# Layernormed, adjacency-masked softmax attention over graph nodes with a residual add

A Trainium2 kernel in raw Bass, and a series of changes to it. Each change is traced through the code, then its result is given.

The kernel walks 48 row tiles of 128 rows against 6144 nodes: PE makes scores in six 1024-column chunks, Vector masks them into `probs`, Scalar exponentiates, and PE transposes and multiplies with the node features into `ps_o`. SP loads each tile's adjacency as three 2048-column chunks into `adj_i`, and Pool converts each into the single-buffered `absent`, which `mask` subtracts from scores prescaled by 2^-64. `absent_done` counts conversions (three a tile), `adj_in[c]` counts loads of chunk c in sixteens, and `taken` counts Vector's `relu_h` and `mask` instructions, plus one `memset` near the end. A prologue prepares the node tables and tile 0's masked scores, then `step` runs twelve turns per tile while the next tile's scores and masks are interleaved. All ordering between engines, and between dependent instructions of one engine other than PE's in-order matmuls, comes from semaphores.

## The reference

~~~python
import numpy as np
import jax
import jax.numpy as jnp
def _softmax(x, axis=-1):
    return jax.nn.softmax(x, axis=axis)
def _gelu(x):
    return jax.nn.gelu(x, approximate=True)
def _silu(x):
    return jax.nn.silu(x)
def _sigmoid(x):
    return jax.nn.sigmoid(x)
def _layernorm(x, axis=-1, eps=1e-05):
    m = jnp.mean(x, axis=axis, keepdims=True)
    v = jnp.var(x, axis=axis, keepdims=True)
    return (x - m) / jnp.sqrt(v + eps)
def _scatter_add(tgt, idx, src, axis=0):
    return tgt.at[idx].add(src)
def _segment_sum(src, seg, n):
    return jax.ops.segment_sum(src, seg, n)
kernel_name = 'mk_adj_preln_d1_adj_r2_42ec4a'
def setup_inputs(seed: int=0):
    np.random.seed(seed)
    _w = jnp.asarray
    def _rec_inputs():
        import jax
        import jax.numpy as jnp
        _gk = jax.random.key(seed)
        x = -0.001003 + 1 * jax.random.normal(jax.random.fold_in(_gk, 1), (6144, 128), jnp.float32)
        _a = jax.random.bernoulli(jax.random.fold_in(_gk, 2), 0.000651042, (6144, 6144))
        adj = _a.astype(jnp.int32)
        return (x, adj)
    x, adj = _rec_inputs()
    def _L0_gnn_setup():
        import jax, jax.numpy as jnp
        import numpy as np
        M = 6144
        N = 6144
        D = 128
        TEMPERATURE = 0.07
        NEG_PAD = jnp.float32(-2 ** 32 + 1)
        key = jax.random.key(seed)
        k1, k2, k3, k4 = jax.random.split(key, 4)
        xx_anchor = jax.random.normal(k1, (M, D), dtype=jnp.float32)
        inp = jax.random.normal(k2, (N, D), dtype=jnp.float32)
        adj = (jax.random.uniform(k3, (M, N)) < 0.002).astype(jnp.int32)
        limit = jnp.sqrt(6.0 / (D + D)).astype(jnp.float32)
        weight = jax.random.uniform(k4, (D, D), minval=-limit, maxval=limit, dtype=jnp.float32)
        return {'xx_anchor': xx_anchor, 'input': inp, 'adj': adj, 'weight': weight}
    _L0_gnn_all = _L0_gnn_setup()
    _L0_gnn_in = {k: v for k, v in _L0_gnn_all.items() if k in ('input', 'weight')}
    del _L0_gnn_all
    return {'x': x, 'adj': adj, 'L0_gnn_input': _L0_gnn_in['input'], 'L0_gnn_weight': _L0_gnn_in['weight']}
def reference(x, adj, L0_gnn_input, L0_gnn_weight):
    import jax
    import jax.numpy as jnp
    def _L0_gnn_ref(xx_anchor, input, adj, weight):
        import jax, jax.numpy as jnp
        import numpy as np
        M = 6144
        N = 6144
        D = 128
        TEMPERATURE = 0.07
        NEG_PAD = jnp.float32(-2 ** 32 + 1)
        anchor_adj = jnp.einsum('md,de,ne->mn', xx_anchor, weight, input)
        scores = jnp.where(adj > 0, anchor_adj, NEG_PAD)
        atten = jax.nn.softmax(scores / TEMPERATURE, axis=1)
        return atten @ input
    h = jnp.maximum(_layernorm(x, axis=-1), 0.0)
    x = x + _L0_gnn_ref(h, L0_gnn_input, adj, L0_gnn_weight)
    return x
_drawn_inputs = setup_inputs
def setup_inputs(seed=0):
    import zlib
    import numpy as np
    out = dict(_drawn_inputs(seed))
    spreads = {}
    factors = {}
    for name, (base, spread) in spreads.items():
        noise = np.random.default_rng([zlib.crc32(name.encode()), seed]).standard_normal(out[name].shape)
        drawn = base * np.exp(spread * noise) if base else spread * noise
        out[name] = jnp.asarray(drawn.astype(out[name].dtype))
    for name, factor in factors.items():
        out[name] = (out[name] * factor).astype(out[name].dtype)
    return out
~~~

## The kernel

This version passes the check below.

~~~python
import concourse.bass as bass
from concourse import mybir
from contextlib import ExitStack
def gnn_masked_attention_kernel(
    nc: bass.Bass,
    x: bass.AP,
    adj: bass.AP,
    nodes: bass.AP,
    weight: bass.AP,
    out: bass.AP,
):
    fp32 = mybir.dt.float32
    fp32r = mybir.dt.float32r
    bf16 = mybir.dt.bfloat16
    fp16 = mybir.dt.float16
    int32 = mybir.dt.int32
    ALU = mybir.AluOpType
    ACT = mybir.ActivationFunctionType
    AX = mybir.AxisListType
    M, D = x.shape
    N = nodes.shape[0]
    P = 128
    TILES = M // P
    BLOCKS = N // P
    TURN = 512
    TURNS = N // TURN
    PER_TURN = TURN // P
    SCORE = 1024
    SCORES = N // SCORE
    CONV = 2048
    CONVS = N // CONV
    PER_CONV = CONV // SCORE
    PER_EXP = SCORE // TURN
    PARTS = 4
    PART = BLOCKS // PARTS
    PART_TURNS = TURNS // PARTS
    EXPONENT = 0xFF << 23
    NODES_TOP = 14
    LEAST_FIELD = 16
    EPS = 1e-5
    SMALL = 2.0 ** -64
    EXP_SCALE = 2.0 ** 64 / 0.07
    LOWEST = -3.0e38
    AHEAD = 2
    BANKS = 3
    S_AT = {0: 1, 2: 2, 3: 3, 5: 4, 6: 5}
    H_AT = 4
    E_EARLY = (0, 1)
    E_LATE = {1: 2, 3: 3, 5: 4, 7: 5}
    adj_v = adj.rearrange("(t p) n -> t p n", p=P)
    x_v = x.rearrange("(t p) d -> t p d", p=P)
    out_v = out.rearrange("(t p) d -> t p d", p=P)
    nodes_v = nodes.rearrange("(b p) d -> p b d", p=P)
    ctx = ExitStack()
    with ctx:
        def sb(name, shape, dt):
            return ctx.enter_context(nc.sbuf_tensor(name, shape, dt))
        def pb(name, shape, dt):
            return ctx.enter_context(nc.psum_tensor(name, shape, dt))
        def sem(name):
            return ctx.enter_context(nc.semaphore(name))
        yT_hi = sb("yT_hi", [P, N], fp32r)
        yT_lo = sb("yT_lo", [P, N], fp32r)
        v = sb("v", [P, BLOCKS, 2, D], fp16)
        nodes_raw = sb("nodes_raw", [P, BLOCKS, D], fp32)
        probs = sb("probs", [P, 2, N], fp32)
        adj_i = sb("adj_i", [P, CONVS, CONV], int32)
        absent = sb("absent", [P, CONVS, CONV], bf16)
        pT_hi = sb("pT_hi", [P, BANKS, TURN], fp16)
        pT_lo = sb("pT_lo", [P, BANKS, TURN], fp16)
        hT = sb("hT", [P, 2, P], fp32)
        hT_hi = sb("hT_hi", [P, 2, P], fp32r)
        hT_lo = sb("hT_lo", [P, 2, P], fp32r)
        h = sb("h", [P, 2, D], fp32)
        x_ln = sb("x_ln", [P, 2, D], fp32)
        x_res = sb("x_res", [P, 2, D], fp32)
        fin_a = sb("fin_a", [P, 2, D], fp32)
        fin = sb("fin", [P, 2, D], fp32)
        ident = sb("ident", [P, P], fp32)
        w = sb("w", [P, D], fp32)
        wT = sb("wT", [P, D], fp32)
        minus_half = sb("minus_half", [P, 1], fp32)
        stats = sb("stats", [P, 2, 6], fp32)
        mean_var = sb("mean_var", [P, 2, 2], fp32)
        var_eps = sb("var_eps", [P, 2, 1], fp32)
        rstd = sb("rstd", [P, 2, 1], fp32)
        chunk_max = sb("chunk_max", [P, 2, SCORES], fp32)
        row_max = sb("row_max", [P, 2, 1], fp32)
        neg_max = sb("neg_max", [P, 2, 1], fp32)
        chunk_sum = sb("chunk_sum", [P, 2, SCORES], fp32)
        row_sum = sb("row_sum", [P, 2, 1], fp32)
        recip = sb("recip", [P, 2, 1], fp32)
        inv_sum = sb("inv_sum", [P, 2, 1], fp32)
        part_max = sb("part_max", [P, PARTS], fp32)
        nodes_max = sb("nodes_max", [P, 1], fp32)
        nodes_top = sb("nodes_top", [P, 1], fp32)
        field = sb("field", [P, 1], int32)
        down = sb("down", [P, 1], int32)
        scale_bits = sb("scale_bits", [P, 1], int32)
        unscale_bits = sb("unscale_bits", [P, 1], int32)
        scale = scale_bits[:, :].bitcast(fp32)
        unscale = unscale_bits[:, :].bitcast(fp32)
        nodesT = probs[:, 1, 0:2 * TURN].rearrange("p (s n) -> p s n", s=2)
        ps_s = [pb(f"ps_s{i}", [P, SCORE], fp32) for i in range(2)]
        ps_t = [pb(f"ps_t{i}", [P, TURN], fp32) for i in range(BANKS)]
        ps_o = pb("ps_o", [P, 512], fp32)
        w_in = sem("w_in")
        nodes_in = [sem(f"nodes_in{i}") for i in range(PARTS)]
        x_ln_in = [sem(f"x_ln_in{i}") for i in range(2)]
        x_res_in = [sem(f"x_res_in{i}") for i in range(2)]
        adj_in = [sem(f"adj_in{i}") for i in range(CONVS)]
        stored = [sem(f"stored{i}") for i in range(2)]
        ident_zero = sem("ident_zero")
        ident_done = sem("ident_done")
        half_done = sem("half_done")
        absent_done = sem("absent_done")
        stats_done = sem("stats_done")
        aggr_done = sem("aggr_done")
        var_done = sem("var_done")
        rstd_done = sem("rstd_done")
        h_done = sem("h_done")
        h_turned = sem("h_turned")
        hT_hi_done = sem("hT_hi_done")
        hT_lo_done = sem("hT_lo_done")
        turned = sem("turned")
        w_turned = sem("w_turned")
        wT_done = sem("wT_done")
        nodes_turned = sem("nodes_turned")
        nodesT_done = sem("nodesT_done")
        part_max_done = sem("part_max_done")
        nodes_max_done = sem("nodes_max_done")
        nodes_top_done = sem("nodes_top_done")
        scale_steps = sem("scale_steps")
        turn_freed = sem("turn_freed")
        y_made = sem("y_made")
        y_hi_done = sem("y_hi_done")
        y_lo_done = sem("y_lo_done")
        v_hi_done = sem("v_hi_done")
        v_lo_done = sem("v_lo_done")
        scores_made = sem("scores_made")
        taken = sem("taken")
        max_done = sem("max_done")
        neg_max_done = sem("neg_max_done")
        exp_done = sem("exp_done")
        pT_hi_done = sem("pT_hi_done")
        pv_done = sem("pv_done")
        sum_done = sem("sum_done")
        recip_done = sem("recip_done")
        inv_done = sem("inv_done")
        fin_a_done = sem("fin_a_done")
        fin_done = sem("fin_done")
        pool_waited = sem("pool_waited")
        dve_waited = sem("dve_waited")
        def turn_no(t, k):
            return t * TURNS + k
        nodes_bank = ps_t[0:2]
        y_bank = [ps_t[2], ps_o]
        H_PLACE = 1 + sum(k < H_AT for k in S_AT)
        ROUND = SCORES + 1
        def score_no(u, j):
            return u * ROUND + (2 + SCORES - ROUND + j + (j >= H_PLACE))
        def h_no(u):
            return u * ROUND + (2 + SCORES - 2 * ROUND + H_PLACE)
        def score_area(u_par, j):
            return ps_s[(u_par * ROUND + 2 + SCORES - ROUND + j + (j >= H_PLACE)) % 2]
        def h_area(u_par):
            return ps_s[(u_par * ROUND + 2 + SCORES + H_PLACE) % 2]
        def steps(eng, step):
            for t in range(3):
                step(t, t % 2, t)
            with eng.Fori(3, TILES - 4, 2) as i:
                step(i, 1, None)
                step(i + 1, 0, None)
            for t in range(TILES - 3, TILES):
                step(t, t % 2, t)
        def loads(u, s):
            return u * 8 + (16 - 8 * s)
        def has(at, ahead):
            return at is None or at + ahead < TILES
        block = ctx.enter_context(nc.Block())
        @block.sync
        def _(sp):
            sp.dma_start(w[:, :], weight).then_inc(w_in, 16)
            for t in range(2):
                sp.dma_start(x_ln[:, t, :], x_v[t]).then_inc(x_ln_in[t], 16)
            for i in range(PARTS):
                blocks = slice(i * PART, (i + 1) * PART)
                sp.dma_start(nodes_raw[:, blocks, :], nodes_v[:, blocks, :]).then_inc(nodes_in[i], 16)
                if i != 1:
                    c = max(i - 1, 0)
                    sp.dma_start(adj_i[:, c, :], adj_v[0][:, c * CONV:(c + 1) * CONV]).then_inc(adj_in[c], 16)
            sp.dma_start(x_res[:, 0, :], x_v[0]).then_inc(x_res_in[0], 16)
            sp.wait_ge(h_done, 1)
            sp.dma_start(x_ln[:, 0, :], x_v[2]).then_inc(x_ln_in[0], 16)
            for c in range(CONVS):
                sp.wait_ge(absent_done, c + 1)
                sp.dma_start(adj_i[:, c, :], adj_v[1][:, c * CONV:(c + 1) * CONV]).then_inc(adj_in[c], 16)
            def step(t, par, at):
                if has(at, 3):
                    sp.wait_ge(h_done, t + 2)
                    s = (par + 3) % 2
                    sp.dma_start(x_ln[:, s, :], x_v[t + 3]).then_inc(x_ln_in[s], 16)
                if has(at, 2):
                    for c in range(CONVS):
                        sp.wait_ge(absent_done, t * CONVS + (CONVS + c + 1))
                        sp.dma_start(adj_i[:, c, :], adj_v[t + 2][:, c * CONV:(c + 1) * CONV])\
                            .then_inc(adj_in[c], 16)
                if has(at, 1):
                    if at != 0:
                        sp.wait_ge(fin_done, t)
                    s = (par + 1) % 2
                    sp.dma_start(x_res[:, s, :], x_v[t + 1]).then_inc(x_res_in[s], 16)
            steps(sp, step)
        @block.gpsimd
        def _(pool):
            nc.gpsimd.memset(ident[:, :], 0.0).then_inc(ident_zero, 1)
            nc.gpsimd.memset(minus_half[:, :], -0.5).then_inc(half_done, 1)
            pool.wait_ge(ident_zero, 1)
            nc.gpsimd.affine_select(out=ident[:, :], in_=ident[:, :], compare_op=ALU.not_equal, fill=1.0,
                                    base=0, pattern=[[-1, P]], channel_multiplier=1).then_inc(ident_done, 1)
            pool.wait_ge(half_done, 1)
            def make_h(u, s, free):
                pool.wait_ge(aggr_done, u + 1)
                pool.sem_inc(pool_waited, 1)
                nc.gpsimd.tensor_scalar(var_eps[:, s, :], mean_var[:, s, 1:2], EPS, None, ALU.add)\
                    .then_inc(var_done, 1)
                pool.wait_ge(var_done, u + 1)
                nc.gpsimd.tensor_tensor(rstd[:, s, :], var_eps[:, s, :], minus_half[:, :], ALU.pow)\
                    .then_inc(rstd_done, 1)
                pool.wait_ge(rstd_done, u + 1)
                if free:
                    pool.wait_ge(h_turned, u - 1)
                pool.sem_inc(pool_waited, 1)
                nc.gpsimd.tensor_scalar(h[:, s, :], x_ln[:, s, :], mean_var[:, s, 0:1], rstd[:, s, :],
                                        ALU.subtract, ALU.mult).then_inc(h_done, 1)
            def convert(u, c, free, at=None):
                pool.wait_ge(adj_in[c], u * 16 + 16)
                if free:
                    last = PER_CONV * (c + 1) - 1
                    pool.wait_ge(taken, 2 + last + 1 if at == 0 else score_no(u - 1, last) + 1)
                pool.sem_inc(pool_waited, 1)
                nc.gpsimd.tensor_scalar(absent[:, c, :], adj_i[:, c, :], 0.0, None, ALU.is_le)\
                    .then_inc(absent_done, 1)
            make_h(0, 0, False)
            make_h(1, 1, False)
            for c in range(CONVS):
                convert(0, c, False)
            pool.wait_ge(nodes_max_done, 1)
            nc.gpsimd.partition_all_reduce(nodes_top[:, :], nodes_max[:, :], P, bass.bass_isa.ReduceOp.max)\
                .then_inc(nodes_top_done, 1)
            def step(t, par, at):
                if has(at, 1):
                    for c in range(CONVS):
                        convert(t + 1, c, True, at)
                if has(at, 2):
                    make_h(t + 2, par, True)
            steps(pool, step)
        @block.scalar
        def _(act):
            def split_h(u, s, free):
                act.wait_ge(taken, h_no(u) + 1 if free else u + 1)
                if free:
                    act.wait_ge(scores_made, u * SCORES - SCORES)
                nc.scalar.activation(hT_hi[:, s, :], hT[:, s, :], ACT.Copy).then_inc(hT_hi_done, 1)
            def exp(u, s, c):
                act.wait_ge(neg_max_done, u + 1)
                part = probs[:, s, c * SCORE:(c + 1) * SCORE]
                nc.scalar.activation(part, part, ACT.Exp, bias=neg_max[:, s, :], scale=EXP_SCALE,
                                     accum_out=chunk_sum[:, s, c:c + 1]).then_inc(exp_done, 1)
            def v_hi(i):
                if i == 0:
                    act.wait_ge(scale_steps, 4)
                blocks = slice(i * PART, (i + 1) * PART)
                nc.scalar.activation(v[:, blocks, 0, :], nodes_raw[:, blocks, :], ACT.Copy, scale=scale)\
                    .then_inc(v_hi_done, 1)
            for k in range(TURNS + 1):
                if k < TURNS:
                    act.wait_ge(nodes_turned, k + 1)
                    if k >= 2:
                        act.wait_ge(y_made, k - 1)
                    nc.scalar.activation(nodesT[:, k % 2, :], nodes_bank[k % 2][:, :], ACT.Copy)\
                        .then_inc(nodesT_done, 1)
                if k >= 1:
                    act.wait_ge(y_made, k)
                    nc.scalar.activation(yT_hi[:, (k - 1) * TURN:k * TURN], y_bank[(k - 1) % 2][:, :], ACT.Copy)\
                        .then_inc(y_hi_done, 1)
                if k == 1:
                    for u in range(2):
                        split_h(u, u, False)
            for i in range(2):
                v_hi(i)
            for c in E_EARLY:
                exp(0, 0, c)
            def step(t, par, at):
                for k in range(TURNS):
                    act.wait_ge(turned, turn_no(t, k) + 1)
                    if k >= BANKS or at != 0:
                        act.wait_ge(pv_done, t * TURNS + (k + 1 - BANKS))
                    nc.scalar.activation(pT_hi[:, k % BANKS, :], ps_t[k % BANKS][:, :], ACT.Copy)\
                        .then_inc(pT_hi_done, 1)
                    if k in E_LATE:
                        exp(t, par, E_LATE[k])
                    if at == 0 and k in (2, 6):
                        v_hi(2 + k // 6)
                    if k == H_AT + 1 and has(at, 2):
                        split_h(t + 2, par, True)
                    if k == H_AT + 2 and at != 0:
                        act.wait_ge(fin_done, t)
                        act.dma_start(out_v[t - 1], fin[:, 1 - par, :]).then_inc(stored[1 - par], 16)
                if has(at, 1):
                    for c in E_EARLY:
                        exp(t + 1, 1 - par, c)
            steps(act, step)
            act.wait_ge(fin_done, TILES)
            last = (TILES - 1) % 2
            act.dma_start(out_v[TILES - 1], fin[:, last, :]).then_inc(stored[last], 16)
            for s in range(2):
                act.wait_ge(stored[s], 16 * (TILES // 2))
        @block.vector
        def _(dve):
            def x_stats(u, s):
                dve.wait_ge(x_ln_in[s], loads(u, s))
                nc.vector.bn_stats(stats[:, s, :], x_ln[:, s, :]).then_inc(stats_done, 1)
                dve.wait_ge(stats_done, u + 1)
                dve.sem_inc(dve_waited, 1)
                nc.vector.bn_aggr(mean_var[:, s, :], stats[:, s, :]).then_inc(aggr_done, 1)
            def relu_h(u, s, area):
                dve.wait_ge(h_turned, u + 1)
                nc.vector.tensor_scalar(hT[:, s, :], area[:, 0:P], 0.0, SMALL, ALU.max, ALU.mult)\
                    .then_inc(taken, 1)
            def lo_h(u, s):
                dve.wait_ge(hT_hi_done, u + 1)
                nc.vector.tensor_tensor(hT_lo[:, s, :], hT[:, s, :], hT_hi[:, s, :].bitcast(fp32), ALU.subtract)\
                    .then_inc(hT_lo_done, 1)
            def mask(u, s, j, area):
                dve.wait_ge(absent_done, u * CONVS + (j // PER_CONV + 1))
                dve.wait_ge(scores_made, u * SCORES + (j + 1))
                dve.sem_inc(dve_waited, 1)
                c, part = j // PER_CONV, j % PER_CONV
                nc.vector.tensor_tensor_reduce(
                    out=probs[:, s, j * SCORE:(j + 1) * SCORE],
                    in0=area[:, :], in1=absent[:, c, part * SCORE:(part + 1) * SCORE],
                    scale=1.0, scalar=LOWEST, op0=ALU.subtract, op1=ALU.max,
                    accum_out=chunk_max[:, s, j:j + 1]).then_inc(taken, 1)
            def find_max(u, s, chunks):
                dve.wait_ge(taken, chunks)
                nc.vector.tensor_reduce(row_max[:, s, :], chunk_max[:, s, :], AX.X, ALU.max).then_inc(max_done, 1)
            def negate_max(u, s):
                dve.wait_ge(max_done, u + 1)
                nc.vector.tensor_scalar(neg_max[:, s, :], row_max[:, s, :], -EXP_SCALE, None, ALU.mult)\
                    .then_inc(neg_max_done, 1)
            def invert_sum(u, s):
                dve.wait_ge(exp_done, u * SCORES + SCORES)
                nc.vector.reduce_sum(row_sum[:, s, :], chunk_sum[:, s, :], AX.X).then_inc(sum_done, 1)
                dve.wait_ge(sum_done, u + 1)
                nc.vector.reciprocal(recip[:, s, :], row_sum[:, s, :]).then_inc(recip_done, 1)
                dve.wait_ge(recip_done, u + 1)
                nc.vector.tensor_scalar(inv_sum[:, s, :], recip[:, s, :], unscale, None, ALU.mult)\
                    .then_inc(inv_done, 1)
            def finish(u, s, free):
                dve.wait_ge(inv_done, u + 1)
                dve.wait_ge(x_res_in[s], loads(u, s))
                dve.wait_ge(pv_done, u * TURNS + TURNS)
                nc.vector.scalar_tensor_tensor(out=fin_a[:, s, :], in0=ps_o[:, 0:D], scalar=inv_sum[:, s, :],
                                               in1=x_res[:, s, :], op0=ALU.mult, op1=ALU.add)\
                    .then_inc(fin_a_done, 1)
                dve.wait_ge(fin_a_done, u + 1)
                if free:
                    dve.wait_ge(stored[s], loads(u - 2, s))
                nc.vector.scalar_tensor_tensor(out=fin[:, s, :], in0=ps_o[:, D:2 * D], scalar=inv_sum[:, s, :],
                                               in1=fin_a[:, s, :], op0=ALU.mult, op1=ALU.add)\
                    .then_inc(fin_done, 1)
            def y_lo(k):
                dve.wait_ge(y_hi_done, k + 1)
                cols = slice(k * TURN, (k + 1) * TURN)
                nc.vector.tensor_tensor(yT_lo[:, cols], y_bank[k % 2][:, :], yT_hi[:, cols].bitcast(fp32),
                                        ALU.subtract).then_inc(y_lo_done, 1)
            def v_lo(i):
                dve.wait_ge(v_hi_done, i + 1)
                dve.wait_ge(scale_steps, 4)
                blocks = slice(i * PART, (i + 1) * PART)
                nc.vector.scalar_tensor_tensor(out=v[:, blocks, 1, :], in0=nodes_raw[:, blocks, :], scalar=scale,
                                               in1=v[:, blocks, 0, :], op0=ALU.mult, op1=ALU.subtract)\
                    .then_inc(v_lo_done, 1)
            def nodes_scale():
                dve.wait_ge(nodes_top_done, 1)
                nc.vector.tensor_scalar(field[:, :], nodes_top[:, :].bitcast(int32), EXPONENT, None,
                                        ALU.bitwise_and).then_inc(scale_steps, 1)
                dve.wait_ge(scale_steps, 1)
                nc.vector.tensor_scalar(down[:, :], field[:, :], float(LEAST_FIELD << 23),
                                        float((2 * 127 + NODES_TOP) << 23), ALU.max, ALU.subtract)\
                    .then_inc(scale_steps, 1)
                nc.vector.tensor_scalar(unscale_bits[:, :], field[:, :], float(LEAST_FIELD << 23),
                                        float(NODES_TOP << 23), ALU.max, ALU.subtract).then_inc(scale_steps, 1)
                dve.wait_ge(scale_steps, 3)
                nc.vector.tensor_scalar(scale_bits[:, :], down[:, :], -1.0, None, ALU.mult)\
                    .then_inc(scale_steps, 1)
            dve.wait_ge(w_turned, 1)
            nc.vector.tensor_copy(wT[:, :], ps_o[:, 0:D]).then_inc(wT_done, 1)
            x_stats(0, 0)
            x_stats(1, 1)
            def find_part_max(i):
                dve.wait_ge(nodes_in[i], 16)
                nc.vector.tensor_reduce(part_max[:, i:i + 1], nodes_raw[:, i * PART:(i + 1) * PART, :], AX.XY,
                                        ALU.max, apply_absolute_value=True).then_inc(part_max_done, 1)
            find_part_max(0)
            for u in range(2):
                relu_h(u, u, ps_s[u])
            for k in range(TURNS):
                y_lo(k)
                if k == 1:
                    for u in range(2):
                        lo_h(u, u)
                if k in (2, 3, 5):
                    find_part_max({2: 1, 3: 2, 5: 3}[k])
                if k == 6:
                    dve.wait_ge(part_max_done, PARTS)
                    nc.vector.reduce_max(nodes_max[:, :], part_max[:, :], AX.X).then_inc(nodes_max_done, 1)
                if k == 8:
                    nodes_scale()
                if k >= 4 and k % 2 == 0:
                    mask(0, 0, k // 2 - 2, ps_s[k // 2 % 2])
            mask(0, 0, SCORES - 2, ps_s[(SCORES - 2) % 2])
            mask(0, 0, SCORES - 1, ps_s[(SCORES - 1) % 2])
            find_max(0, 0, 2 + SCORES)
            negate_max(0, 0)
            v_lo(0)
            def step(t, par, at):
                nxt = 1 - par
                if at != 0:
                    finish(t - 1, nxt, at is None or at > 2)
                if at == 0:
                    mask(1, 1, 0, score_area(1, 0))
                for k in range(TURNS):
                    dve.wait_ge(pT_hi_done, t * TURNS + (k + 1))
                    nc.vector.tensor_tensor(pT_lo[:, k % BANKS, :], ps_t[k % BANKS][:, :],
                                            pT_hi[:, k % BANKS, :], ALU.subtract)\
                        .then_inc(turn_freed, 1)
                    if k >= 2 and S_AT.get(k - 2) == SCORES - 1 and has(at, 1):
                        find_max(t + 1, nxt, score_no(t + 1, SCORES - 1) + 1)
                    if k >= 3 and S_AT.get(k - 3) == SCORES - 1 and has(at, 1):
                        negate_max(t + 1, nxt)
                    if k - 1 in S_AT and has(at, 1):
                        j = S_AT[k - 1]
                        mask(t + 1, nxt, j, score_area(nxt, j))
                    if at == 0 and k in (2, 5, 8):
                        v_lo(1 + k // 3)
                    if k == 1 and has(at, 2):
                        x_stats(t + 2, par)
                    if k == H_AT + 1:
                        if has(at, 2):
                            relu_h(t + 2, par, h_area(par))
                        elif has(at, 1):
                            nc.vector.memset(hT[:, par, 0:1], 0.0).then_inc(taken, 1)
                    if k == H_AT + 5 and has(at, 2):
                        lo_h(t + 2, par)
                    if k == TURNS - 1:
                        invert_sum(t, par)
                if has(at, 2):
                    mask(t + 2, par, 0, score_area(par, 0))
            steps(dve, step)
            finish(TILES - 1, (TILES - 1) % 2, True)
        @block.tensor
        def _(pe):
            def turn_h(u, s, area):
                pe.wait_ge(h_done, u + 1)
                nc.tensor.transpose(area[:, 0:P], h[:, s, :], ident[:, :]).then_inc(h_turned, 1)
            def scores(s, j, area):
                for part, ys in ((hT_hi, (yT_hi, yT_lo)), (hT_lo, (yT_hi,))):
                    for q in range(SCORE // 512):
                        cols = slice(j * SCORE + q * 512, j * SCORE + (q + 1) * 512)
                        for n, y in enumerate(ys):
                            last = nc.tensor.matmul(area[:, q * 512:(q + 1) * 512], part[:, s, :], y[:, cols],
                                                    start=(part is hT_hi and n == 0), stop=(part is hT_lo))
                last.then_inc(scores_made, 1)
            def turn(t, s, k):
                for b in range(PER_TURN):
                    col = k * TURN + b * P
                    last = nc.tensor.transpose(ps_t[k % BANKS][:, b * P:(b + 1) * P], probs[:, s, col:col + P],
                                               ident[:, :])
                last.then_inc(turned, 1)
            def product(k):
                for b in range(PER_TURN):
                    blk = k * PER_TURN + b
                    end = blk == BLOCKS - 1
                    nc.tensor.matmul(ps_o[:, 0:2 * D], pT_hi[:, k % BANKS, b * P:(b + 1) * P],
                                     v[:, blk, :, :].rearrange("p s d -> p (s d)"),
                                     start=(blk == 0), stop=end, skip_group_check=True)
                    last = nc.tensor.matmul(ps_o[:, 0:D], pT_lo[:, k % BANKS, b * P:(b + 1) * P], v[:, blk, 0, :],
                                            start=False, stop=end, skip_group_check=True)
                last.then_inc(pv_done, 1)
            pe.wait_ge(ident_done, 1)
            pe.wait_ge(w_in, 16)
            nc.tensor.transpose(ps_o[:, 0:D], w[:, :], ident[:, :]).then_inc(w_turned, 1)
            for k in range(TURNS + 2):
                if k < TURNS:
                    if k % PART_TURNS == 0:
                        pe.wait_ge(nodes_in[k // PART_TURNS], 16)
                    if k >= 2:
                        pe.wait_ge(nodesT_done, k - 1)
                    for b in range(PER_TURN):
                        last = nc.tensor.transpose(nodes_bank[k % 2][:, b * P:(b + 1) * P],
                                                   nodes_raw[:, k * PER_TURN + b, :], ident[:, :])
                    last.then_inc(nodes_turned, 1)
                y = k - 1
                if 0 <= y < TURNS:
                    pe.wait_ge(nodesT_done, y + 1)
                    if y == 0:
                        pe.wait_ge(wT_done, 1)
                    if y >= 2:
                        pe.wait_ge(y_lo_done, y - 1)
                    nc.tensor.matmul(y_bank[y % 2][:, :], wT[:, :], nodesT[:, y % 2, :], start=True, stop=True)\
                        .then_inc(y_made, 1)
                if k == 1:
                    for u in range(2):
                        turn_h(u, u, ps_s[u])
                if k >= 3 and k % 2 == 1:
                    j = (k - 3) // 2
                    if j == 0:
                        pe.wait_ge(hT_lo_done, 1)
                    pe.wait_ge(y_lo_done, 2 * (j + 1))
                    pe.wait_ge(taken, j + 1)
                    scores(0, j, ps_s[j % 2])
            def step(t, par, at):
                nxt = 1 - par
                def next_scores(j):
                    pe.wait_ge(taken, score_no(t + 1, j) - 1)
                    scores(nxt, j, score_area(nxt, j))
                def first_scores(u, s):
                    pe.wait_ge(taken, score_no(u, 0) - 1)
                    pe.wait_ge(hT_lo_done, u + 1)
                    scores(s, 0, score_area(s, 0))
                def next_turn(k):
                    if k % PER_EXP == 0:
                        pe.wait_ge(exp_done, t * SCORES + (k // PER_EXP + 1))
                    if at != 0 or k >= BANKS:
                        pe.wait_ge(turn_freed, turn_no(t, k) + 1 - BANKS)
                    turn(t, par, k)
                if at == 0:
                    first_scores(1, 1)
                    next_scores(1)
                for k in range(AHEAD):
                    next_turn(k)
                for k in range(TURNS):
                    if k + AHEAD < TURNS:
                        next_turn(k + AHEAD)
                    if k in S_AT and has(at, 1) and not (at == 0 and S_AT[k] == 1):
                        next_scores(S_AT[k])
                    if k == H_AT and has(at, 2):
                        pe.wait_ge(taken, h_no(t + 2) - 1)
                        turn_h(t + 2, par, h_area(par))
                    if k == 0 and at != 0:
                        pe.wait_ge(fin_done, t)
                    if k == TURNS - 1 and has(at, 2):
                        first_scores(t + 2, par)
                    pe.wait_ge(turn_freed, turn_no(t, k) + 1)
                    if at == 0 and k % PART_TURNS == 0:
                        pe.wait_ge(v_lo_done, k // PART_TURNS + 1)
                    product(k)
            steps(pe, step)
_INS = ["x", "adj", "L0_gnn_input", "L0_gnn_weight"]
def kernel(**inputs):
    import numpy as _np
    import concourse.bacc as _bacc
    from concourse import mybir as _mybir
    from concourse.bass_utils import run_bass_kernel_spmd as _run
    nc = _bacc.Bacc("TRN2", target_bir_lowering=False, num_devices=1)
    arrays, args = {}, []
    for name in _INS:
        a = _np.ascontiguousarray(inputs[name])
        arrays[f"in_{name}_dram"] = a
        args.append(nc.dram_tensor(f"in_{name}_dram", a.shape, _mybir.dt.from_np(a.dtype), kind="ExternalInput").ap())
    shape = inputs["x"].shape
    args.append(nc.dram_tensor("out_0_dram", shape, _mybir.dt.float32, kind="ExternalOutput").ap())
    gnn_masked_attention_kernel(nc, *args)
    r = _run(nc, [arrays], core_ids=[0])
    return r.results[0]["out_0_dram"]
~~~

## The check

Each version is built for the chip and then run in the instruction-level simulator with its race detector on. The run must end, and the outputs must be finite and agree with the reference within bounds. A version can fail by a data race (a PSUM bank conflict among them), a semaphore race, a deadlock, NaN or inf, wrong values, a read of memory that it has not written, or a refusal by the build. The simulator fills memory that was never written with NaN and refuses most reads of bytes that still belong to an earlier tile.

## Change 1, to the kernel above

This one passes the check and is taken as given; a later change starts from it.

~~~diff
--- before.py
+++ after.py
@@ -342,6 +342,14 @@
                     in0=area[:, :], in1=absent[:, c, part * SCORE:(part + 1) * SCORE],
                     scale=1.0, scalar=LOWEST, op0=ALU.subtract, op1=ALU.max,
                     accum_out=chunk_max[:, s, j:j + 1]).then_inc(taken, 1)
+            def convert(u, c):
+                dve.wait_ge(adj_in[c], u * 16 + 16)
+                if not isinstance(u, int) or u > 0:
+                    last = PER_CONV * (c + 1) - 1
+                    first = isinstance(u, int) and u == 1
+                    dve.wait_ge(taken, 2 + last + 1 if first else score_no(u - 1, last) + 1)
+                nc.vector.tensor_scalar(absent[:, c, :], adj_i[:, c, :], 0.0, None, ALU.is_le)\
+                    .then_inc(absent_done, 1)
             def find_max(u, s, chunks):
                 dve.wait_ge(taken, chunks)
                 nc.vector.tensor_reduce(row_max[:, s, :], chunk_max[:, s, :], AX.X, ALU.max).then_inc(max_done, 1)
~~~

## Change 2, on top of change 1

~~~diff
--- before.py
+++ after.py
@@ -233,25 +233,12 @@
                 pool.sem_inc(pool_waited, 1)
                 nc.gpsimd.tensor_scalar(h[:, s, :], x_ln[:, s, :], mean_var[:, s, 0:1], rstd[:, s, :],
                                         ALU.subtract, ALU.mult).then_inc(h_done, 1)
-            def convert(u, c, free, at=None):
-                pool.wait_ge(adj_in[c], u * 16 + 16)
-                if free:
-                    last = PER_CONV * (c + 1) - 1
-                    pool.wait_ge(taken, 2 + last + 1 if at == 0 else score_no(u - 1, last) + 1)
-                pool.sem_inc(pool_waited, 1)
-                nc.gpsimd.tensor_scalar(absent[:, c, :], adj_i[:, c, :], 0.0, None, ALU.is_le)\
-                    .then_inc(absent_done, 1)
             make_h(0, 0, False)
             make_h(1, 1, False)
-            for c in range(CONVS):
-                convert(0, c, False)
             pool.wait_ge(nodes_max_done, 1)
             nc.gpsimd.partition_all_reduce(nodes_top[:, :], nodes_max[:, :], P, bass.bass_isa.ReduceOp.max)\
                 .then_inc(nodes_top_done, 1)
             def step(t, par, at):
-                if has(at, 1):
-                    for c in range(CONVS):
-                        convert(t + 1, c, True, at)
                 if has(at, 2):
                     make_h(t + 2, par, True)
             steps(pool, step)
@@ -426,6 +413,10 @@
                     nc.vector.reduce_max(nodes_max[:, :], part_max[:, :], AX.X).then_inc(nodes_max_done, 1)
                 if k == 8:
                     nodes_scale()
+                if k in (3, 6, 9):
+                    convert(0, k // 3 - 1)
+                if k == TURNS - 1:
+                    convert(1, 0)
                 if k >= 4 and k % 2 == 0:
                     mask(0, 0, k // 2 - 2, ps_s[k // 2 % 2])
             mask(0, 0, SCORES - 2, ps_s[(SCORES - 2) % 2])
@@ -433,6 +424,8 @@
             find_max(0, 0, 2 + SCORES)
             negate_max(0, 0)
             v_lo(0)
+            for c in range(1, CONVS):
+                convert(1, c)
             def step(t, par, at):
                 nxt = 1 - par
                 if at != 0:
@@ -451,6 +444,8 @@
                     if k - 1 in S_AT and has(at, 1):
                         j = S_AT[k - 1]
                         mask(t + 1, nxt, j, score_area(nxt, j))
+                    if k in (2, 5, 8) and has(at, 2):
+                        convert(t + 2, k // 3)
                     if at == 0 and k in (2, 5, 8):
                         v_lo(1 + k // 3)
                     if k == 1 and has(at, 2):
~~~

The change removes the Pool engine's `convert` and issues every conversion from the Vector engine, in the prologue and at turns 2, 5 and 8 of each step but the last two. Two things are to be checked: whether each `taken` count awaited in `convert` is reached by Vector instructions issued earlier, and whether the `adj_in` and `absent_done` waits between sync and Vector form no cycle.

`taken` is incremented by Vector's `relu_h` and `mask`, and by one `memset` after the last conversion. In the prologue two `relu_h` and masks j = 0, 1 at turns 4 and 6 bring it to 4, which `convert(1, 0)` awaits at turn 11. `convert(1, 1)` and `convert(1, 2)` await 6 and 8 and follow all six masks. In a step, tile t+1's masks run j = 0 before turn 0, then j = 1 to 5 at turns 1, 3, 4, 6, 7. The conversions at turns 2, 5 and 8 await masks 1, 3 and 5; in step 0 these are counts 10, 12 and 15. Every awaited increment belongs to an earlier Vector instruction. The same holds for `mask`'s `absent_done` counts: tile 0's conversions at turns 3, 6 and 9 precede masks 0, 2 and 4, tile 1's come before `step`, and tile t + 2's precede its first mask at the end of step t.

`convert(0, c)` awaits 16 on `adj_in[c]`, from SP's opening loads, which wait for nothing. `convert(u, c)` is increment 3u + c + 1 of `absent_done`, the exact count SP awaits before loading chunk c of tile u + 1 for `convert(u + 1, c)`. SP's `h_done` and `fin_done` waits ahead of a step's adjacency loads rest on work of the prologue or earlier steps. Each wait therefore reaches back to an earlier tile, and no circle closes.

Verdict: it passes the check.

Result: the version passed the check.

## Change 3, on top of change 2

~~~diff
--- before.py
+++ after.py
@@ -415,17 +415,17 @@
                     nodes_scale()
                 if k in (3, 6, 9):
                     convert(0, k // 3 - 1)
-                if k == TURNS - 1:
-                    convert(1, 0)
                 if k >= 4 and k % 2 == 0:
                     mask(0, 0, k // 2 - 2, ps_s[k // 2 % 2])
+                if k in (7, 11):
+                    convert(1, k // 4 - 1)
             mask(0, 0, SCORES - 2, ps_s[(SCORES - 2) % 2])
             mask(0, 0, SCORES - 1, ps_s[(SCORES - 1) % 2])
             find_max(0, 0, 2 + SCORES)
+            for c in range(1, CONVS):
+                convert(1, c)
             negate_max(0, 0)
             v_lo(0)
-            for c in range(1, CONVS):
-                convert(1, c)
             def step(t, par, at):
                 nxt = 1 - par
                 if at != 0:
~~~

The change moves prologue conversions of the second tile to turns 7 and 11, and moves the `range(1, CONVS)` loop ahead of `negate_max`. Two things are to be checked: whether each tile's chunk is converted exactly once before `step` begins, and whether `absent_done` reaches each count awaited by the sync loads only after the `adj_i` chunk to be overwritten was read.

In the prologue `convert(0, k // 3 - 1)` at turns 3, 6 and 9 handles tile 0's chunks 0, 1 and 2. `convert(1, k // 4 - 1)` gives tile 1's chunk 0 at turn 7 and chunk 1 at turn 11, and the `range(1, CONVS)` loop after `find_max` gives chunks 1 and 2. Chunk 1 of tile 1 is converted twice.

Vector issues these in order, so `absent_done` becomes 1 at turn 3, 2 at turn 6, 3 at turn 7 and 4 at turn 9. SP's prologue loop awaits `c + 1`; at count 3 it loads `adj_v[1]` into `adj_i[:, 2, :]`. That third increment is now `convert(1, 0)`. `convert(0, 2)` reads the same chunk at turn 9, awaiting `adj_in[2]` at 16 only, which the first load already satisfied.

The new load can therefore overwrite the chunk before or during the read. The double conversion is a second fault: count 5 releases tile 2's chunk 1 load ahead of the second `convert(1, 1)`. That read follows `find_max`, so turn 9 is met first, and tile 0 can be masked with tile 1's adjacency.

Verdict: it fails with a data race.

Result: the version failed with a data race.

~~~text
RaceCondition: Single-core race (core 0)
READ(adj_i) without proper synchronization with prior op WRITE(adj_i) that updates adj_in2 to 32, but this READ only waited on adj_in2 >= 16. The prior op is SDMA packets on HWDGE queue of SP (qSPDynamicHW) engines 0,1,2,3,4,5,6,7,8,9,10,11,12,13,14,15 (#14 on engine 0).
Prior Instruction I-70 :  SP DMACopy wait:S[absent_done]>=3 out=[dt.int32@adj_i_set+4096:[[6144, 128], [1, 2048]]] in=[dt.int32@in_adj_dram_set+790528:[[6144, 128], [1, 2048]]] queue=qSPDynamicHW mode=Copy oob_is_err=True cce_op=AluOpType.bypass single_packet=False ant_dge_precooked=True  update:S[adj_in2]+=16
[cut]
~~~

## Change 4, on top of change 2

~~~diff
--- before.py
+++ after.py
@@ -331,10 +331,6 @@
                     accum_out=chunk_max[:, s, j:j + 1]).then_inc(taken, 1)
             def convert(u, c):
                 dve.wait_ge(adj_in[c], u * 16 + 16)
-                if not isinstance(u, int) or u > 0:
-                    last = PER_CONV * (c + 1) - 1
-                    first = isinstance(u, int) and u == 1
-                    dve.wait_ge(taken, 2 + last + 1 if first else score_no(u - 1, last) + 1)
                 nc.vector.tensor_scalar(absent[:, c, :], adj_i[:, c, :], 0.0, None, ALU.is_le)\
                     .then_inc(absent_done, 1)
             def find_max(u, s, chunks):
@@ -422,10 +418,10 @@
             mask(0, 0, SCORES - 2, ps_s[(SCORES - 2) % 2])
             mask(0, 0, SCORES - 1, ps_s[(SCORES - 1) % 2])
             find_max(0, 0, 2 + SCORES)
+            for c in range(1, CONVS):
+                convert(1, c)
             negate_max(0, 0)
             v_lo(0)
-            for c in range(1, CONVS):
-                convert(1, c)
             def step(t, par, at):
                 nxt = 1 - par
                 if at != 0:
~~~

The change deletes the `taken` wait from the Vector engine's `convert` and moves the second tile's remaining prologue conversions between `find_max` and `negate_max`. Two things are to be checked: whether each write of `absent[:, c, :]` is ordered after the previous tile's `mask` reads of that chunk, and whether `absent_done` still counts conversions in the order that `mask` and the sync loads assume.

`convert(1, 0)` follows `nodes_scale`, whose `scale_steps` waits cover masks 0 and 1, and the moved pair follows the wait on `taken` at 8 in `find_max`. In step 0, `convert(2, 0)` follows the `stats_done` wait of `x_stats`, issued after mask 1, and `convert(2, 2)` follows the next `find_max`. `convert(2, 1)` at turn 5 overwrites `absent[:, 1, :]`, read by masks 2 and 3 at turns 3 and 4. Its `adj_in[1]` wait for 48 goes back to `convert(1, 1)`; `pT_hi_done` at 6 goes back to `turn_freed` at 3, Vector's turn 2; mask 3's `scores_made` goes back to `taken` at 10, mask 1. No wait covers mask 2, so the write is unordered with its read.

`absent_done` still runs 1 to 3 for tile 0 and 4 to 6 for tile 1, so its waiters' counts stand.

The Trainium skill's page "VectorE: DVE Perf Modes" measures the same-engine hazard for a read after a write, not for a write after a read, so it does not show that a chip would be harmed; the simulator's ordering rule is what breaks.

Verdict: it fails with a data race.

Result: the version failed with a data race.

~~~text
RaceCondition: Single-core race (core 0)
WRITE(absent) without proper synchronization with prior op READ(absent) which is DVE instruction #64, but this WRITE is only synchronized with DVE instructions through #60.
Prior Instruction I-1017 : DVE TENSOR_TENSOR_REDUCE_SUB_MAX out=[dt.float32@probs_set+8192:[[12288, 128], [1, 1024]], dt.float32@chunk_max_set+8:[[12, 128], [1, 1]]] in=[dt.float32@ps_s0_set:[[1024, 128], [1, 1024]], dt.bfloat16@absent_set+2048:[[6144, 128], [1, 1024]], -300000000000000000000000000000000000000, 1] isa_opcode=174 verify=True op_name=TENSOR_TENSOR_REDUCE_SUB_MAX rd1_en=True subdim=0 shape=CustomDveShape.TTSS imm2=0.0 row=1 perf_max=0 stateful=False 
[cut]
~~~
